# A change to a kernel

A Trainium2 kernel in Tile. Each change is traced through the code before it is run; then its result is given, and at the end why.

## The inputs

From the reference program:

~~~python
kernel_name = 'mk_conv_attn_hybrid_d4_conv_nchw96_8ba86c'
~~~

The reference program's inputs, by name, type and shape:

~~~text
x: float32 [4, 96, 64, 64]
L0_conv_ln_g: float32 [2, 96]
L0_conv_ln_b: float32 [2, 96]
L0_conv_in_w: float32 [2, 96, 384]
L0_conv_conv_w: float32 [2, 192, 4]
L0_conv_conv_b: float32 [2, 192]
L0_conv_xproj_w: float32 [2, 192, 38]
L0_conv_dt_w: float32 [2, 6, 192]
L0_conv_dt_b: float32 [2, 192]
L0_conv_A_log: float32 [2, 192, 16]
L0_conv_Dp: float32 [2, 192]
L0_conv_out_w: float32 [2, 192, 96]
L0_conv_gp_w: float32 [96, 96]
L0_conv_gp_b: float32 [96]
L0_conv_fus_w: float32 [96, 192]
L0_conv_fus_b: float32 [96]
L0_conv_bn_g: float32 [96]
L0_conv_bn_b: float32 [96]
L1_conv_conv_w: float32 [96, 1, 7, 7]
L1_conv_conv_b: float32 [96]
L1_conv_ln_g: float32 [96]
L1_conv_ln_b: float32 [96]
L1_conv_w1: float32 [96, 384]
L1_conv_b1: float32 [384]
L1_conv_w2: float32 [384, 96]
L1_conv_b2: float32 [96]
L1_conv_layer_scale: float32 [96, 1, 1]
L2_attn_Wqkv: float32 [96, 288]
L2_attn_bqkv: float32 [288]
L2_attn_Wff: float32 [96, 96]
L2_attn_bff: float32 [96]
L2_ffn_W1: float32 [384, 96]
L2_ffn_b1: float32 [384]
L2_ffn_W2: float32 [96, 384]
L2_ffn_b2: float32 [96]
L3_attn_w1: float32 [192, 96]
L3_attn_bn1_gamma: float32 [192]
L3_attn_bn1_beta: float32 [192]
L3_attn_bn1_mean: float32 [192]
L3_attn_bn1_var: float32 [192]
L3_attn_r: float32 [192, 192]
L3_attn_i: float32 [192, 192]
L3_attn_rb: float32 [192]
L3_attn_ib: float32 [192]
L3_attn_w2: float32 [96, 192]
L3_attn_bn2_gamma: float32 [96]
L3_attn_bn2_beta: float32 [96]
L3_attn_bn2_mean: float32 [96]
L3_attn_bn2_var: float32 [96]
L3_ffn_W1: float32 [384, 96]
L3_ffn_b1: float32 [384]
L3_ffn_W2: float32 [96, 384]
L3_ffn_b2: float32 [96]
~~~

## The kernel

This version passes the check below. Parts that the changes do not touch are left out, as marked.

~~~python
from contextlib import ExitStack
import numpy as np
import concourse.bass as bass
import concourse.tile as tile
from concourse import mybir
from concourse.masks import make_identity
F32 = mybir.dt.float32
F16 = mybir.dt.float16
F8 = mybir.dt.float8e5
BF16 = mybir.dt.bfloat16
AF = mybir.ActivationFunctionType
ALU = mybir.AluOpType
PSUM = bass.MemoryType.PSUM
DRAM = bass.MemoryType.DRAM
B, C, HW, L = 4, 96, 64, 4096
NT = B * L
T = 1024
NSC = L // T
MB = 512
EPS = 1e-5
DIN, NST, DTR = 192, 16, 6
HID = 384
N1, N2, NF = 128, 32, 192
# ... lines 24 to 41 left out
class Net:
# ... lines 43 to 57 left out
    def consts(self, ctx):
        tc, nc, ins = self.tc, self.nc, self.ins
        pool = ctx.enter_context(tc.tile_pool(name="const", bufs=1))
# ... lines 61 to 71 left out
        self.center = pool.tile([C, C], F32, name="center")
        nc.vector.tensor_scalar_add(self.center, self.ident[:C, :C], -1.0 / C)
        self.stats = pool.tile([C, NT // MB, 6], F32, name="stats")
        self.osc = pool.tile([C, 1], F32, name="osc")
        self.osh = pool.tile([C, 1], F32, name="osh")
    def layer0(self, dram, scratch):
        tc, nc, ins = self.tc, self.nc, self.ins
        x_in = ins["x"]
        with ExitStack() as ctx:
            cp = ctx.enter_context(tc.tile_pool(name="l0c", bufs=1))
            psum = ctx.enter_context(tc.tile_pool(name="l0p", bufs=2, space=PSUM))
            psum_x = ctx.enter_context(tc.tile_pool(name="l0x", bufs=2, space=PSUM))
            psum_y = ctx.enter_context(tc.tile_pool(name="l0y", bufs=1, space=PSUM))
# ... lines 85 to 90 left out
            def small(rows, cols):
                return psum.tile([128, MB], F32, name="w_ps", tag="ps")[:rows, :cols]
# ... lines 93 to 109 left out
            with tc.tile_pool(name="l0s", bufs=1) as wk:
# ... lines 111 to 116 left out
                rows = wk.tile([C + 1, 2 * 4 * DIN], F32, name="conv_taps")
                for a in range(0, 2 * 4 * DIN, MB):
                    ps = small(C + 1, MB)
                    nc.tensor.matmul(ps, one, row[:, a : a + MB], start=True, stop=True)
                    nc.scalar.copy(rows[:, a : a + MB], ps)
                rows = rows.rearrange("p (i k d) -> p i k d", i=2, k=4)
# ... lines 123 to 125 left out
                for i in range(2):
                    nc.vector.tensor_scalar_mul(aug[:, :C], self.ident[:C, :C], self.v(f"ln_g{i}"))
                    nc.vector.tensor_copy(aug[:, C:], self.v(f"ln_b{i}"))
                    ps = small(C + 1, HID)
                    nc.tensor.matmul(ps, aug, in_w[:, i], start=True, stop=True)
                    for k in range(4):
                        nc.vector.tensor_mul(
                            w_x[:, i, :, k, :],
                            ps[:, :DIN].rearrange("p (h c) -> p h c", h=2),
                            rows[:, i, k].rearrange("p (h c) -> p h c", h=2),
# ... lines 136 to 144 left out
                for h in range(2):
                    ps = small(C, C)
                    nc.tensor.matmul(ps, owt[:, h * C : (h + 1) * C], fus[:, 0, :], start=True, stop=True)
                    nc.vector.tensor_copy(fo[:, h, :], ps)
            wk = ctx.enter_context(tc.tile_pool(name="l0w", bufs=1))
# ... lines 150 to 158 left out
            xd = dram.tile([C, B, T], F32, name="xd")
            halves = [slice(a, a + MB) for a in range(0, T, MB)]
            AHEAD = 3
            def tile_ps(rows=C):
                return psum.tile([128, MB], F32, name="ps", tag="ps")[:rows]
# ... lines 164 to 169 left out
            def global_pool():
# ... lines 171 to 179 left out
                ps = small(C, B)
                nc.tensor.matmul(ps, gpw, pool4, start=True, stop=True)
                gp = cp.tile([C, B], F32, name="gp")
                nc.scalar.activation(gp, ps, AF.Relu, scale=1.0 / L, bias=self.v("gp_b"))
                yield
                ps = small(C, B)
# ... lines 186 to 192 left out
            def first_stage(k):
                b, s, i = items[k]
                m = made[k]
                steps = {}
                def at_slot(t):
                    def keep(f):
                        steps.setdefault(t - 24, []).append(f)
# ... lines 200 to 208 left out
                def _():
                    m["ps"] = [tile_ps(), tile_ps()]
                    for at, ps in zip(halves, m["ps"]):
                        nc.tensor.matmul(ps, self.center, m["xn"][:, at], start=True, stop=True)
                @at_slot(-5)
                def _():
                    m["sq"] = wk.tile([C, T], F32, name="sq", tag="sq")
                    for at, ps in zip(halves, m["ps"]):
                        nc.scalar.activation(m["sq"][:, at], ps, AF.Square)
                        nc.scalar.copy(n[:C, 3 + at.start : 3 + at.stop], ps)
                @at_slot(-4)
                def _():
                    m["ps"] = [tile_ps(), tile_ps()]
# ... lines 222 to 235 left out
                def conv(o, at):
# ... lines 237 to 241 left out
                    m["xc", o, at.start] = ps
                def evict(o, at):
                    nc.scalar.copy(m["xc"][:, o, at], m["xc", o, at.start])
                units = [(o, at) for o in range(2) for at in halves]
                for t, unit in enumerate(units):
                    at_slot(t - 1)(lambda unit=unit: conv(*unit))
                    if t == 0:
                        at_slot(0)(lambda: m.update(xc=wk.tile([C, 2, T], F32, name="xc", tag="xc", bufs=2)))
                    at_slot(t)(lambda unit=unit: evict(*unit))
                @at_slot(3)
                def _():
                    nc.scalar.activation(m["xc"], m["xc"], AF.Silu)
# ... lines 254 to 257 left out
                def _():
                    m["ps"] = [tile_ps(128), tile_ps(128)]
                    for at, ps in zip(halves, m["ps"]):
                        for h in range(2):
                            nc.tensor.matmul(
                                ps[:nb], xproj[:, i, h], m["xc"][:, h, at], start=h == 0, stop=h == 1
                            )
                @at_slot(7)
                def _():
                    for at, ps in zip(halves, m["ps"]):
                        nc.scalar.copy(r3[:32, at], ps[:32])
                        nc.scalar.copy(dbl[:nb, at], ps[:nb])
                    cd = m["cd"] = dram.tile([2 * NST, T], F32, name="cd", tag="cd", bufs=2)
# ... lines 271 to 274 left out
                def next_part(r):
                    rows = slice(32 * r + 32, 32 * r + 64)
                    for at, ps in zip(halves, m["ps"]):
                        nc.scalar.copy(r3[rows, at], ps[rows])
# ... lines 279 to 282 left out
                    m["ps"] = [tile_ps(), tile_ps()]
                    for at, ps in zip(halves, m["ps"]):
                        nc.tensor.matmul(ps, dtw[:, i, h * C : (h + 1) * C], dbl[:, at], start=True, stop=True)
                def dt_out(h):
                    if h == 0:
                        m["delta"] = wk.tile([C, 2, T], F32, name="delta", tag="delta")
                    for at, ps in zip(halves, m["ps"]):
                        nc.scalar.copy(m["delta"][:, h, at], ps)
# ... lines 291 to 299 left out
                    m["ps"] = [tile_ps(), tile_ps()]
# ... lines 301 to 303 left out
                def z_out(o):
                    if o == 0:
                        m["z"] = wk.tile([C, 2, T], F32, name="z", tag="z", bufs=2)
                    for at, ps in zip(halves, m["ps"]):
                        nc.scalar.copy(m["z"][:, o, at], ps)
# ... lines 309 to 313 left out
                def _():
                    m["dd"], m["ud"] = [], []
                    for h in range(2):
                        d = dram.tile([C, T], F32, name=f"dd{h}", tag=f"dd{h}", bufs=2)
                        nc.sync.dma_start(d, m["delta"][:, h])
                        m["dd"].append(d)
                def du(h):
                    u = wk.tile([C, T], F32, name="du", tag="du")
                    nc.gpsimd.tensor_mul(u, m["delta"][:, h], m["xc"][:, h])
                    d = dram.tile([C, T], F32, name=f"ud{h}", tag=f"ud{h}", bufs=2)
# ... lines 324 to 341 left out
                return steps
# ... lines 343 to 360 left out
            half = [(0, 0), (0, 1), (0, 2), (3, 0), (1, 0), (1, 1), (1, 2), (3, 1), (2, 0), (2, 1), (3, 2), (2, 2)]
            order = [(h, g, j) for h in range(2) for g, j in half]
# ... lines 363 to 370 left out
            def rep(m):
                k, t = divmod(m, NTL)
# ... lines 373 to 376 left out
            def exp(m):
                k, t = divmod(m, NTL)
# ... lines 379 to 386 left out
            def times_b(m):
                k, t = divmod(m, NTL)
# ... lines 389 to 391 left out
            def scan(m, x, u):
                k, t = divmod(m, NTL)
                b, s, i = items[k]
                h, g, j = order[t]
                if on_pool(m):
                    u = made[k].pop(("u", t))
# ... lines 398 to 402 left out
                nc.vector.tensor_tensor_scan(hs[:, 1:], made[k].pop(("da", t)), u, 0.0 if s == 0 else st, ALU.mult, ALU.add)
            def times_c(m):
                k, t = divmod(m, NTL)
                hs = made[k]["hs", t]
                nc.gpsimd.tensor_mul(hs[:, :T], hs[:, 1:], made[k]["crep", order[t][1]])
            def keep_state(m):
                k, t = divmod(m, NTL)
                b, s, i = items[k]
                col = column(t)
                if s < NSC - 1:
                    nc.scalar.copy(state[:, b, i, col : col + 1], made[k]["hs", t][:, T:])
            def start_y(k, h):
                y = made[k]["y"] = psum_y.tile([C, T], F32, name="y", tag="y")
                mm(y, dp[:, items[k][2], h], made[k]["xc"][:, h])
# ... lines 417 to 430 left out
            def project(k):
                b, s, i = items[k]
                x, z = made[k]["x"], made[k]["z"]
                for at in halves:
                    ps = made[k]["out", at.start] = tile_ps()
                    nc.tensor.matmul(ps, fus[:, 0] if i else self.ident[:C, :C], x[:, at], start=True, stop=False)
                    for h in range(2):
                        w = fo[:, h] if i else out_w[:, 0, h]
                        nc.tensor.matmul(ps, w, z[:, h, at], start=False, stop=h == 1)
            def finish(k):
                b, s, i = items[k]
                o = wk.tile([C, T], F32, name="o", tag="sq")
                a = b * L + s * T
                for at in halves:
                    ps = made[k]["out", at.start]
                    if i == 0:
                        nc.scalar.copy(o[:, at], ps)
# ... lines 448 to 454 left out
            with tc.manual_schedule(engines=engines):
# ... lines 456 to 458 left out
                for m in range(first, last + 8):
                    k, t = divmod(m, NTL)
                    if 0 <= m < last:
                        scan(m, *xu)
                    if 0 <= m + 1 < last:
                        if on_pool(m + 1):
                            exp(m + 1)
                        elif on_pool(m):
# ... lines 467 to 475 left out
                    for k0 in range(max(k - 1, 0), min(k + 1, len(items))):
                        for h0 in range(2):
                            at, o = m - 24 * k0 - 12 * h0, 12 * h0
                            if at == 4:
                                start_y(k0, h0)
# ... lines 481 to 487 left out
                            if at == 14:
                                gate(k0, h0)
                            if at == 13 and h0 == 1:
                                made[k0]["x"] = load_x(*items[k0])
                            if at == 16 and h0 == 1:
                                project(k0)
                            if at == 17 and h0 == 1:
# ... lines 495 to 506 left out
    def consts2(self, wk, small):
# ... lines 508 to 516 left out
        ps = small(128, 4)
# ... lines 518 to 533 left out
        self.ffn = {}
        for k in ("f2", "f3"):
            a = wk.tile([C, HID], F32, name="w1raw", tag="raww1")
            nc.sync.dma_start(a, ins[f"{k}_w1"])
            w1 = pool.tile([C, HID], F8, name=f"{k}w1q")
            nc.vector.tensor_copy(w1, a, saturate=False)
            a = wk.tile([128, 3, C], F32, name="w2raw", tag="raww2")
            nc.sync.dma_start(a, ins[f"{k}_w2"])
            w2 = pool.tile([128, 3, C], F8, name=f"{k}w2q")
            nc.vector.tensor_copy(w2, a, saturate=False)
            b1 = pool.tile([128, 3], F32, name=f"{k}b1q")
            b2 = pool.tile([C, 1], F32, name=f"{k}b2q")
            for b, src in ((b1, self.v128(f"{k}_b1", 0, 3)), (b2, self.v(f"{k}_b2"))):
                q = wk.tile(list(b.shape), F8, name="bq", tag=f"bq{b.shape[0]}{k}")
                nc.vector.tensor_copy(q, src, saturate=False)
                nc.vector.tensor_copy(b, q)
            self.ffn[k] = (w1, w2, b1, b2)
        self.a_w1 = load("a_w1", [C + 1, NF])
        rows = wk.tile([C + 1, 4, NF], F32, name="bn1_rows")
        nc.sync.dma_start(rows, ins["bn1_rows"].partition_broadcast(C + 1))
        s1 = wk.tile([C + 1, NF], F32, name="bn1_s")
        nc.scalar.activation(s1, rows[:, 3, :], AF.Sqrt, bias=self.eps[: C + 1])
        nc.vector.reciprocal(s1, s1)
        nc.vector.tensor_mul(s1, s1, rows[:, 0, :])
        nc.vector.tensor_mul(self.a_w1[:C], self.a_w1[:C], s1[:C])
        shift = wk.tile([C + 1, NF], F32, name="bn1_b")
        nc.vector.tensor_mul(shift, s1, rows[:, 2, :])
        nc.vector.tensor_sub(self.a_w1[C:], rows[C:, 1, :], shift[C:])
# ... lines 562 to 564 left out
        self.b2 = pool.tile([C, 1], F32, name="bn2_b")
        nc.vector.tensor_mul(self.b2, self.s2, self.v("m2"))
        nc.vector.tensor_sub(self.b2, self.v("be2"), self.b2)
# ... lines 568 to 572 left out
        for half in range(2):
            ps = small(C, C)
            nc.tensor.matmul(ps, raw[:, half * C : (half + 1) * C], gain, start=True, stop=True)
            nc.vector.tensor_copy(self.a_w2[:, half], ps)
        self.dft1 = load("dft1", [N1, 2 * 65])
# ... lines 578 to 580 left out
    def layer1(self, scratch, t):
        tc, nc, ins = self.tc, self.nc, self.ins
        NR = L // 128
        GC = 4
        engines = {mybir.EngineType.PE, mybir.EngineType.DVE, mybir.EngineType.Activation, mybir.EngineType.Pool}
        with ExitStack() as ctx:
            xpool = ctx.enter_context(tc.tile_pool(name="l1x", bufs=1))
            xt = xpool.tile([128, C, B, NR + 4], F32, name="xt")
            cb = xpool.tile([C, 1], F32, name="cb")
            with (
                tc.manual_schedule(engines=engines),
                tc.tile_pool(name="l1a", bufs=1) as wk,
                tc.tile_pool(name="l1ap", bufs=1, space=PSUM) as psum,
            ):
                for at in (slice(0, 2), slice(NR + 2, NR + 4)):
                    nc.gpsimd.memset(xt[:, :, :, at], 0.0)
                def tokens(b, s):
                    at = slice(b * L + s * T, b * L + (s + 1) * T)
# ... lines 599 to 604 left out
                def turn(b, s):
                    for h in range(2):
                        ps = psum.tile([128, 4, C], F32, name="xt_ps", tag="xt", bufs=4)
                        for d in range(4):
                            a = b * L + s * T + (4 * h + d) * 128
# ... lines 610 to 614 left out
                        else:
                            nc.scalar.copy(dst, ps)
# ... lines 617 to 622 left out
                ps = psum.tile([128, 4, C], F32, name="cb_ps", tag="xt", bufs=4)[:C, 0, :1]
                nc.tensor.matmul(ps, self.center, self.v("c_b"), start=True, stop=True)
# ... lines 625 to 635 left out
                def small(rows, cols):
                    ps = psum.tile([128, 4, C], F32, name="w_ps", tag="xt", bufs=4)
                    return ps.rearrange("p a c -> p (a c)")[:rows, :cols]
                x2 = [outer(0)]
                for g in range(C // GC):
                    if g == 8:
                        self.consts2(wk, small)
# ... lines 643 to 645 left out
                    ps = psum.tile([128, GC, B, NR], F32, name="cv_ps", tag="cv", bufs=4)
# ... lines 647 to 656 left out
                    else:
                        nc.scalar.copy(dst, ps)
            wk = ctx.enter_context(tc.tile_pool(name="l1w", bufs=1))
            psum = ctx.enter_context(tc.tile_pool(name="l1p", bufs=1, space=PSUM))
            acc, sq, xc, g = {}, {}, {}, {}
            def back(i):
                ps = psum.tile([C, 4, 128], F32, name="tp_ps", tag="tp")
                b, r = divmod(4 * i, NR)
# ... lines 665 to 668 left out
            def centered(i):
                ps = psum.tile([C, MB], F32, name="xc_ps", tag="ln", bufs=2)
                nc.tensor.matmul(ps, self.center, acc.pop(i), start=True, stop=True)
                sq[i] = wk.tile([C, MB], F32, name="sq", tag="sq", bufs=6)
                nc.scalar.activation(sq[i], ps, AF.Square, bias=cb)
                xc[i] = wk.tile([C, MB], F32, name="xc", tag="xc", bufs=9)
                nc.vector.tensor_scalar_add(xc[i], ps, cb)
            def normed(i):
                ps = psum.tile([C, MB], F32, name="v_ps", tag="ln", bufs=2)
                nc.tensor.matmul(ps, self.ones, sq.pop(i), start=True, stop=True)
                rs = wk.tile([C, MB], F32, name="rs", tag="rs", bufs=3)
                nc.scalar.activation(rs, ps, AF.Ln, scale=1.0 / C, bias=self.eps[:C])
                nc.scalar.activation(rs, rs, AF.Exp, scale=-0.5)
                nc.gpsimd.tensor_mul(xc[i], xc[i], rs)
            def hidden(i):
                g[i] = wk.tile([128, 3, MB], F32, name="g", tag="g", bufs=3)
                n = xc.pop(i)
                for m in range(3):
                    ps = psum.tile([128, MB], F32, name="g_ps", tag="g", bufs=4)
                    nc.tensor.matmul(ps, self.c_w1[:, m * 128 : (m + 1) * 128], n, start=True, stop=True)
                    nc.scalar.activation(g[i][:, m, :], ps, AF.Gelu, bias=self.c_b1[:, m : m + 1])
            def out(i):
                ps = psum.tile([C, MB], F32, name="m_ps", tag="m")
                for m in range(3):
                    nc.tensor.matmul(ps, self.c_w2[:, m, :], g[i][:, m, :], start=m == 0, stop=m == 2)
                g.pop(i)
                td = t[:, i * MB : (i + 1) * MB]
                nc.vector.scalar_tensor_tensor(td, ps, self.c_b2, td, ALU.add, ALU.add)
            n = NT // MB
            with tc.manual_schedule(engines=engines):
                for i in range(4):
                    back(i)
                    if i:
                        centered(i - 1)
                centered(3)
                for i in range(0, n, 4):
                    nc.scalar.preload_act_table_set(ACT_EXP_LN)
                    more = i + 4 < n
                    for d in range(4):
                        normed(i + d)
                        if more:
                            back(i + 4 + d)
                    hidden(i)
                    for d in range(4):
                        if more:
                            centered(i + 4 + d)
                        if d < 3:
                            hidden(i + d + 1)
                        out(i + d)
    def norm_steps(self, t, wk, psum):
# ... lines 719 to 726 stand in the diff
            ps = psum.tile([C, MB], F32, name="v_ps", tag="v")
            nc.tensor.matmul(ps, self.ones, sq.pop(i), start=True, stop=True)
            r = rs[i] = wk.tile([C, MB], F32, name="rs", tag="rs", bufs=3)
            nc.scalar.activation(r, ps, AF.Ln, scale=1.0 / C, bias=self.eps[:C])
            nc.scalar.activation(r, r, AF.Exp, scale=-0.5)
# ... lines 732 to 748 stand in the diff
                nc.gpsimd.memset(h[C:], 1.0)
                hs.append(h)
            ht, gram, g = {}, {}, {}
            def block(i):
                b, s = divmod(i, NB)
                return hs[b % 2][:, s * MB : (s + 1) * MB]
            def turn(i):
                h = block(i)
                ps = psum.tile([128, 4, C + 1], F32, name="ht_ps", tag="ht")
                for d in range(4):
                    nc.tensor.matmul(
                        ps[:, d], h[:, d * 128 : (d + 1) * 128], self.ident[: C + 1, : C + 1], start=True, stop=True
                    )
                ht[i] = wk.tile([128, 4, C + 1], F32, name="ht", tag="hts", bufs=2)
                nc.scalar.copy(ht[i], ps)
            def products(i):
                b, s = divmod(i, NB)
                if s == 0:
                    gram[b] = psum.tile([C + 1, C + 1], F32, name="gram", tag="gram")
                h = ht.pop(i)
                for d in range(4):
                    nc.tensor.matmul(
                        gram[b], h[:, d], h[:, d], start=s == 0 and d == 0, stop=s == NB - 1 and d == 3
                    )
            def small(w, x, rows, name):
                ps = psum.tile([C + 1, C], F32, name="small_ps", tag="small")[:rows]
                nc.tensor.matmul(ps, w, x, start=True, stop=True)
                r = wk.tile([C + 1, C], F32, name=name, tag=name)[:rows]
                return r, ps
            def weights(b):
                m = {}
                def one():
                    m["g"] = wk.tile([C + 1, C + 1], F32, name="grams", tag="grams")
                    nc.scalar.copy(m["g"], gram.pop(b))
                def two():
                    m["p"], ps = small(m["g"], self.wkv[:, :C], C + 1, "gk")
                    nc.scalar.copy(m["p"], ps)
                def three():
                    m["m"], ps = small(self.wkv[:, C:], m["p"], C, "kv")
                    nc.vector.tensor_mul(m["m"], ps, self.mask)
                def four():
                    m["w"], ps = small(m["m"], self.wff, C, "mw")
                    nc.scalar.copy(m["w"], ps)
                def five():
                    g[b], ps = small(self.wqt, m["w"], C + 1, "g")
                    nc.scalar.copy(g[b], ps)
                return [one, two, three, four, five]
            def out(i):
                ps = psum.tile([C, MB], F32, name="o_ps", tag="o")
# ... lines 798 to 812 stand in the diff
                        steps = weights((j - 4) // NB)
                else:
                    for f in steps[:1]:
                        f()
                    steps = steps[1:]
                if 0 <= j - 3 < n:
                    turn(j - 3)
# ... lines 820 to 830 stand in the diff
            wk = ctx.enter_context(tc.tile_pool(name=f"{k}w", bufs=2))
            psum = ctx.enter_context(tc.tile_pool(name=f"{k}p", bufs=1, space=PSUM))
# ... lines 833 to 882 stand in the diff
        units = [(b, half) for b in range(B) for half in range(2)]
        its = [(u, g) for u in range(len(units)) for g in range(0, CG, G)]
        with ExitStack() as ctx:
# ... lines 886 to 893 stand in the diff
            def misc(rows):
                return pln.tile([128, MB], F32, name="m_ps", tag="m", bufs=2)[:rows]
            def norm1(b, a, kept):
                ps = misc(C)
                x = t[:, b * L + a : b * L + a + MB]
                nc.tensor.matmul(ps, self.ones, x, start=True, stop=True)
                nc.vector.scalar_tensor_tensor(h[:C, a : a + MB], ps, -1.0 / C, x, ALU.mult, ALU.add)
                kept[a] = wk.tile([C, MB], F32, name="ln_sq", tag="sq", bufs=2)
                nc.scalar.activation(kept[a], h[:C, a : a + MB], AF.Square)
# ... lines 903 to 909 stand in the diff
            def norm(b):
                kept = {}
                steps = [lambda a=a: norm1(b, a, kept) for a in range(0, L, MB)]
                steps2 = [lambda a=a: norm2(a, kept) for a in range(0, L, MB)]
                order = steps[:1]
# ... lines 915 to 934 stand in the diff
                for d in range(G):
                    a = d % 3 * 2 * K1
                    nc.tensor.matmul(ps[:, d // 3, a : a + 2 * K1], hh[u][:, g + d], self.dft1, start=True, stop=True)
                pp = []
                for k in range(2):
                    p = wk.tile([128, G, 2, K1], F32, name=f"p{k}", tag=f"p{k}")
                    nc.vector.tensor_mul(
                        p.rearrange("p (a g) r k -> p a g (r k)", a=2),
                        ps[:, :, : 6 * K1].rearrange("p a (g k) -> p a g k", g=3),
                        self.twid[:, k : k + 1, None, :].to_broadcast([128, 2, 3, 2 * K1]),
                    )
                    pp.append(p)
                f[i] = wk.tile([128, 2, G, K1], F32, name="f", tag="f", bufs=2)
                for r in range(2):
                    nc.gpsimd.tensor_add(f[i][:, r], pp[0][:, :, r, :], pp[1][:, :, 1 - r, :])
            def over_n2(i):
                u, g = its[i]
                cg = units[u][1] * CG + g
                fr, fi = (f[i][:, r].rearrange("p g k -> p (g k)") for r in range(2))
                f.pop(i)
                xr, xi = (pln.tile([128, MB], F32, name=f"x{r}_ps", tag=f"x{r}")[:, : G * K1] for r in "ri")
                nc.tensor.matmul(xi, bc, fi, start=True, stop=False)
                nc.tensor.matmul(xi, nbs, fr, start=False, stop=True)
                nc.tensor.matmul(xr, bc, fr, start=True, stop=False)
                nc.tensor.matmul(xr, bs, fi, start=False, stop=True)
                ec = wk.tile([128, 2, G, K1], F32, name="ec", tag="ec")
                coef = self.v128("id", 0, 96).rearrange("p (k g) -> p k g", k=2)[:, :, cg : cg + G]
                nc.vector.tensor_mul(
                    ec,
                    xi.rearrange("p (o g k) -> p o g k", o=1, g=G).to_broadcast([128, 2, G, K1]),
                    coef[:, :, :, None].to_broadcast([128, 2, G, K1]),
                )
                v = av[i] = wk.tile([128, 4, G, K1], F32, name="av", tag="av", bufs=2)
                for d in range(G):
                    at = slice(d * K1, (d + 1) * K1)
                    for k, (w, bias) in enumerate((("rd", "rb"), ("id", "ib"))):
                        nc.scalar.activation(
                            v[:, k, d], xr[:, at], AF.Identity, scale=self.v128(w, cg + d), bias=self.v128(bias, cg + d)
                        )
                nc.gpsimd.tensor_add(v[:, 2:4], v[:, 0:2], ec)
                nc.gpsimd.tensor_sub(v[:, 0:2], v[:, 0:2], ec)
            def fold(i):
                u, g = its[i]
                v = av.pop(i)
                nc.scalar.activation(v[:, 1:3], v[:, 1:3], AF.Relu)
                z = zz[i] = wk.tile([128, G, 3, K1 - 1], F32, name="zz", tag="zz", bufs=2)
                if g == 0:
                    z64[u] = wk.tile([128, 2, CG], F32, name="z64", tag="z64", bufs=2)
                for k, (one, two, op) in enumerate(((0, 2, ALU.add), (3, 1, ALU.subtract))):
                    nc.vector.scalar_tensor_tensor(
                        z[:, :, 1 + k], v[:, one, :, : K1 - 1], 0.0, v[:, two, :, : K1 - 1], ALU.max, op
                    )
                    nc.vector.scalar_tensor_tensor(
                        z64[u][:, k, g : g + G], v[:, one, :, K1 - 1], 0.0, v[:, two, :, K1 - 1], ALU.max, op
                    )
                nc.scalar.mul(z[:, :, 0], z[:, :, 2], -1.0)
            def over_k2(i):
                u, g = its[i]
                z = zz.pop(i)
                if g == 0:
                    bt[u] = wk.tile([N1, N2, C], F32, name="bt", tag="bt", bufs=2)
                for e in range(0, G, 3):
                    ps = pln.tile([N1, 3, 128], F32, name="i1_ps", tag="i1", bufs=2)
                    for d in range(3):
                        zd = z[:, e + d].rearrange("p k m -> p (k m)")
                        nc.tensor.matmul(ps[:, d], zd[:, 64:], bc, start=True, stop=False)
                        nc.tensor.matmul(ps[:, d], zd[:, :128], bs, start=False, stop=True)
                    nc.scalar.copy(
                        bt[u].rearrange("p n (g c) -> p g n c", c=4)[:, g + e : g + e + 3],
                        ps.rearrange("p g (n c) -> p g n c", c=4),
                    )
            def row64(u):
                ps = misc(CG)[:, :128]
                for k in range(2):
                    nc.tensor.matmul(ps, z64[u][:, k], self.dft64[:, k], start=k == 0, stop=k == 1)
                r = wk.tile([CG, N2, 4], F32, name="r64", tag="r64", bufs=2)
                nc.scalar.copy(r, ps.rearrange("p (n c) -> p n c", c=4))
                d = dram.tile([1, N2 * C], F32, name="d64", tag="d64", bufs=2)
# ... lines 1013 to 1019 stand in the diff
                    nc.tensor.matmul(ps[:, d], bt[u][:, n + d], gt[:, d], start=True, stop=True)
                kept[u, n] = wk.tile([C, MB], F32, name="ys", tag="ys", bufs=2)
                nc.scalar.copy(kept[u, n], ps.rearrange("p n a -> p (n a)"))
            def w2(u, n, kept):
                b, half = units[u]
                ps = misc(C)
                nc.tensor.matmul(ps, self.a_w2[:, half, :], kept.pop((u, n)), start=True, stop=True)
                ps = ps.rearrange("p (n a) -> p n a", n=4)
                td = ft[b][:, n : n + 4]
                if half == 0:
                    nc.vector.scalar_tensor_tensor(td, ps, self.b2, td, ALU.add, ALU.add)
                else:
# ... lines 1032 to 1040 stand in the diff
                    main, fill = [], []
                    ub, k = divmod(j - 2 * PER, PER)
                    if j < len(its):
                        main.append(lambda j=j: over_n1(j))
                    blocks = [(ub, n) for n in (8 * k, 8 * k + 4)] if 0 <= ub < len(units) else []
                    if 2 <= j < len(its) + 2:
                        main.append(lambda j=j: fold(j - 2))
                    if blocks:
                        main.append(lambda: over_k1(*blocks[0], kept))
                    if 1 <= j < len(its) + 1:
                        main.append(lambda j=j: over_n2(j - 1))
                    if blocks:
                        main.append(lambda: (w2(*blocks[0], kept), over_k1(*blocks[1], kept)))
                    if 3 <= j < len(its) + 3:
                        main.append(lambda j=j: over_k2(j - 3))
                    if blocks:
                        main.append(lambda: w2(*blocks[1], kept))
# ... lines 1058 to 1071 stand in the diff
                        take = -(-len(fill) // left)
                        for f1 in fill[:take]:
                            f1()
                        fill, left = fill[take:], left - 1
def build(tc, ins, out):
    net = Net(tc, ins, out)
    with ExitStack() as ctx:
        dram = ctx.enter_context(tc.tile_pool(name="dram", bufs=1, space=DRAM))
        scratch = dram.tile([C, NT], F32, name="scratch")
        net.consts(ctx)
        net.layer0(dram, scratch)
        net.pool2 = ctx.enter_context(tc.tile_pool(name="const2", bufs=1))
# ... lines 1084 to 1092 stand in the diff
def _constants():
    f32 = np.float32
    p, k = np.arange(128), np.arange(C)
    sel_b = np.stack([(k[:, None] % 32 == 4 * g + p[None] // 32) for g in range(4)], 1)
    sel_r = (p[:, None] % 32 == p[None, :32]).astype(f32)
    part = np.zeros((C, 2, C))
    for r in range(2):
        for q in range(r + 1, 3):
            part[32 * r : 32 * r + 32, r, 32 * q : 32 * q + 32] = -np.eye(32)
    mask = ((k[:, None] // 16 == k[None] // 16) * 0.25).astype(f32)
    a, k1 = np.arange(N1), np.arange(65)
    th = 2 * np.pi * np.outer(a, k1) / N1
    dft1 = np.concatenate([np.cos(th), -np.sin(th)], 1) / 64
    th = 2 * np.pi * np.outer(np.repeat(np.arange(N2), 4), k1) / L
    tre, tim = np.cos(th), -np.sin(th)
    twid = np.stack([np.concatenate([tre, tre], 1), np.concatenate([tim, -tim], 1)], 1)
    m = np.arange(N2)
    th = 2 * np.pi * np.outer(m, m) / N2
    eye = np.eye(4)
    bc, bs = np.kron(np.cos(th), eye), np.kron(np.sin(th), eye)
    dft2 = np.concatenate([-bs, bc, bs], 1)
    th = np.pi * np.outer(2 * m + 1, m) / N2
    dft64 = np.stack([np.kron(np.cos(th), eye), np.kron(-np.sin(th), eye)], 1)
    k1 = np.arange(64)
    tok = 32 * a[None] + m[:, None]
    th = 2 * np.pi * (k1[:, None, None] * tok[None] % L) / L
    idft = np.concatenate([np.cos(th), -np.sin(th)], 0) / 64
    idft[64] = (1 - 2 * (a % 2)) / 64
    idft[[0, 64]] /= 2
    return {
        "sel_b": sel_b.astype(f32),
        "part": part.astype(f32),
        "sel_r": sel_r,
        "mask": mask,
        "dft1": dft1.astype(f32),
        "twid": twid.astype(f32),
        "dft2": dft2.astype(f32),
        "dft64": dft64.astype(f32),
        "idft": idft.astype(f32),
    }
def _bands(w):
    y, x = np.meshgrid(np.arange(2), np.arange(HW), indexing="ij")
    y, x = y.reshape(-1), x.reshape(-1)
    dx = x[:, None] - x[None] + 3
    bands = np.zeros((C, 4, 128, 128), np.float32)
    for k, pairs in enumerate(((-1,), (0,), (1,), (-2, 2))):
        for j in pairs:
            dy = 2 * j + y[:, None] - y[None] + 3
# ... lines 1141 to 1143 left out
def _lay_out(i):
# ... lines 1145 to 1155 left out
    v96 |= {"c_b": c["conv_b"], "c_ln_g": c["ln_g"], "c_ln_b": c["ln_b"], "c_b2": c["b2"], "c_ls": c["layer_scale"]}
# ... lines 1157 to 1161 left out
    for k, v in (("c_b1", c["b1"]), ("f2_b1", f["L2_ffn_b1"]), ("f3_b1", f["L3_ffn_b1"])):
# ... lines 1163 to 1171 left out
    arrays = {
        "x": f["x"].reshape(B, C, L),
# ... lines 1174 to 1185 left out
        "c_w1": c["w1"],
        "c_w2": c["w2"].reshape(3, 128, C).transpose(1, 0, 2),
# ... lines 1188 to 1192 left out
        "a_w1": np.concatenate([a["w1"].T, np.zeros((1, NF), np.float32)], 0),
        "a_w2": a["w2"],
    }
    for k in ("f2", "f3"):
        w = f"L{k[1]}_ffn_"
# ... lines 1198 to 1201 left out
def kernel(**inputs):
# ... lines 1203 to 1210 left out
    out = nc.dram_tensor("out", (B, C, L), F32, kind="ExternalOutput").ap()
# ... lines 1212 to 1215 left out
~~~

## The check

Each version is built for the chip and then run in the instruction-level simulator with its race detector on. The run must end, and the outputs must be finite and agree with the reference within bounds. A version can fail by a data race, a semaphore race, a deadlock, NaN or inf, wrong values, a read of memory that it has not written, or a refusal by the build. The simulator fills memory that was never written with NaN and refuses most reads of bytes that still belong to an earlier tile. Tile gives a tile its slot at its first write; tiles of one tag take their slots in the order in which the code first writes them, while other ready work may be reordered; a deadlock over slots is found when the kernel is built. The race detector takes semaphore waits and drains, with what follows from them, as order. Queue order serves between TensorE's matmuls and transposes, except in the row-tile case below; on another engine it does not order a compute instruction's write after an earlier compute instruction's read, whatever the distance. It also counts as data races, when nothing orders them, two engines on one PSUM bank and 32-partition quadrant, reads included; two matmuls from different row tiles of one tiling mode into one bank and quadrant; and two Pool instructions in which different Q7 cores both read or both write the same 16 partitions, the cores being counted from each operand's start partition. A wait on an engine's compute instruction covers its earlier compute instructions. Most reads of SBUF or PSUM bytes last written under another tensor's name are refused, padding included.

## Change 1, to the kernel above

~~~diff
--- before.py
+++ after.py
@@ -719,8 +719,9 @@
         nc = self.nc
         xc, sq, rs = {}, {}, {}
         def center(i):
+            a = i * MB % NT
             xc[i] = psum.tile([C, MB], F32, name="xc_ps", tag="xc", bufs=3)
-            nc.tensor.matmul(xc[i], self.center, t[:, i * MB : (i + 1) * MB], start=True, stop=True)
+            nc.tensor.matmul(xc[i], self.center, t[:, a : a + MB], start=True, stop=True)
             sq[i] = wk.tile([C, MB], F32, name="sq", tag="sq", bufs=3)
             nc.scalar.activation(sq[i], xc[i], AF.Square)
         def scale(i):
@@ -732,17 +733,19 @@
         def norm(i, out, **kw):
             nc.vector.tensor_mul(out, xc.pop(i), rs.pop(i), **kw)
         return center, scale, norm
-    def attention(self, t):
+    def layer2(self, t, h3):
         tc, nc = self.tc, self.nc
         NB = L // MB
         n = B * NB
         engines = {mybir.EngineType.PE, mybir.EngineType.DVE, mybir.EngineType.Activation, mybir.EngineType.Pool}
         with ExitStack() as ctx:
-            wk = ctx.enter_context(tc.tile_pool(name="atw", bufs=1))
-            psum = ctx.enter_context(tc.tile_pool(name="atp", bufs=1, space=PSUM))
+            wk = ctx.enter_context(tc.tile_pool(name="l2w", bufs=1))
+            psum = ctx.enter_context(tc.tile_pool(name="l2p", bufs=1, space=PSUM))
             tc.keep_in_program_order(nc.scalar.preload_act_table_set(ACT_EXP_LN))
             ctx.enter_context(tc.manual_schedule(engines=engines))
             center, scale, norm = self.norm_steps(t, wk, psum)
+            hidden, project, xq = self.ffn_steps("f2", t, wk, psum, ("ht", "gram", "small", "o"))
+            nc.gpsimd.memset(h3[C:], 1.0)
             hs = []
             for k in range(2):
                 h = wk.tile([C + 1, L], F32, name=f"h{k}")
@@ -798,15 +801,20 @@
                 nc.tensor.matmul(ps, g[i // NB], block(i), start=True, stop=True)
                 td = t[:, i * MB : (i + 1) * MB]
                 nc.vector.scalar_tensor_tensor(td, ps, self.v("bff"), td, ALU.add, ALU.add)
-            lag = NB + 4
+            lag = NB + 3
             steps = []
-            for j in range(n + lag + 4):
-                if 0 <= j - 1 < n:
+            for j in range(2 * n + NB + 2):
+                if 0 <= j - 1 < 2 * n + NB:
                     scale(j - 1)
-                if j < n:
+                if j < 2 * n + NB:
                     center(j)
-                if 0 <= j - 2 < n:
-                    norm(j - 2, block(j - 2)[:C])
+                i = j - 2
+                if 0 <= i < n:
+                    norm(i, block(i)[:C])
+                elif n <= i < 2 * n:
+                    norm(i, xq(i - n), saturate=False)
+                elif i >= 2 * n:
+                    norm(i, h3[:C, (i - 2 * n) * MB : (i - 2 * n + 1) * MB])
                 if 0 <= j - 4 < n:
                     products(j - 4)
                     if (j - 4) % NB == NB - 1:
@@ -820,11 +828,47 @@
                 for f in steps[:2]:
                     f()
                 steps = steps[2:]
-                if 0 <= j - 4 - lag + 1 < n:
-                    out(j - 4 - lag + 1)
-    def qffn(self, t, k, out=None):
+                if 0 <= j - 4 - lag < n:
+                    out(j - 4 - lag)
+                if 0 <= j - n - 5 < n:
+                    project(j - n - 5)
+                if 0 <= j - n - 3 < n:
+                    hidden(j - n - 3)
+    def ffn_steps(self, k, t, wk, psum, tags, out=None):
+        nc = self.nc
+        w1, w2, b1, b2 = self.ffn[k]
+        x, hq = {}, {}
+        def xq(i):
+            x[i] = wk.tile([C, MB], F8, name="xq", tag="xq", bufs=2)
+            return x[i]
+        def hidden(i):
+            xi = x.pop(i)
+            q = hq[i] = wk.tile([128, 3, MB], F8, name="hq", tag="hq", bufs=3)
+            for m in range(3):
+                ps = psum.tile([128, MB], F32, name="h_ps", tag=tags[m])
+                nc.tensor.matmul(ps, w1[:, m * 128 : (m + 1) * 128], xi, start=True, stop=True)
+                y = wk.tile([128, MB], F16, name="y", tag="y", bufs=4)
+                nc.scalar.copy(y, ps)
+                y2 = wk.tile([128, MB], F16, name="y2", tag="y2", bufs=4)
+                nc.vector.tensor_scalar(y2, y, b1[:, m : m + 1], 0.0, ALU.add, ALU.max)
+                nc.gpsimd.tensor_copy(q[:, m, :], y2, saturate=False)
+        def project(i):
+            ps = psum.tile([C, MB], F32, name="y_ps", tag=tags[3])
+            q = hq.pop(i)
+            for m in range(3):
+                nc.tensor.matmul(ps, w2[:, m, :], q[:, m], start=m == 0, stop=m == 2)
+            z = wk.tile([C, MB], F16, name="z", tag="z", bufs=2)
+            nc.vector.tensor_copy(z, ps)
+            z2 = wk.tile([C, MB], F16, name="z2", tag="z2", bufs=2)
+            nc.vector.tensor_scalar_add(z2, z, b2)
+            td = t[:, i * MB : (i + 1) * MB]
+            nc.gpsimd.tensor_add(td, td, z2)
+            if out is not None:
+                b, s = divmod(i, L // MB)
+                nc.sync.dma_start(out[b, :, s * MB : (s + 1) * MB], td)
+        return hidden, project, xq
+    def qffn(self, t, k, out):
         tc, nc = self.tc, self.nc
-        w1, w2, b1, b2 = self.ffn[k]
         n = NT // MB
         engines = {mybir.EngineType.PE, mybir.EngineType.DVE, mybir.EngineType.Activation, mybir.EngineType.Pool}
         with ExitStack() as ctx:
@@ -833,50 +877,19 @@
             tc.keep_in_program_order(nc.scalar.preload_act_table_set(ACT_EXP_LN))
             ctx.enter_context(tc.manual_schedule(engines=engines))
             center, scale, norm = self.norm_steps(t, wk, psum)
-            xq, hq = {}, {}
-            def normed(i):
-                xq[i] = wk.tile([C, MB], F8, name="xq", tag="xq")
-                norm(i, xq[i], saturate=False)
-            def hidden(i):
-                x = xq.pop(i)
-                q = hq[i] = wk.tile([128, 3, MB], F8, name="hq", tag="hq")
-                for m in range(3):
-                    ps = psum.tile([128, MB], F32, name="h_ps", tag="h", bufs=3)
-                    nc.tensor.matmul(ps, w1[:, m * 128 : (m + 1) * 128], x, start=True, stop=True)
-                    y = wk.tile([128, MB], F16, name="y", tag="y", bufs=4)
-                    if m < 2:
-                        nc.scalar.copy(y, ps)
-                    else:
-                        nc.vector.tensor_copy(y, ps)
-                    y2 = wk.tile([128, MB], F16, name="y2", tag="y2", bufs=4)
-                    nc.vector.tensor_scalar(y2, y, b1[:, m : m + 1], 0.0, ALU.add, ALU.max)
-                    nc.gpsimd.tensor_copy(q[:, m, :], y2, saturate=False)
-            def project(i):
-                ps = psum.tile([C, MB], F32, name="y_ps", tag="y")
-                q = hq.pop(i)
-                for m in range(3):
-                    nc.tensor.matmul(ps, w2[:, m, :], q[:, m], start=m == 0, stop=m == 2)
-                z = wk.tile([C, MB], F16, name="z", tag="z")
-                nc.vector.tensor_copy(z, ps)
-                z2 = wk.tile([C, MB], F16, name="z2", tag="z2")
-                nc.vector.tensor_scalar_add(z2, z, b2)
-                td = t[:, i * MB : (i + 1) * MB]
-                nc.gpsimd.tensor_add(td, td, z2)
-                if out is not None:
-                    b, s = divmod(i, L // MB)
-                    nc.sync.dma_start(out[b, :, s * MB : (s + 1) * MB], td)
-            for j in range(n + 4):
+            hidden, project, xq = self.ffn_steps(k, t, wk, psum, ("h0", "h1", "h2", "y"), out)
+            for j in range(n + 5):
                 if 0 <= j - 1 < n:
                     scale(j - 1)
                 if j < n:
                     center(j)
                 if 0 <= j - 2 < n:
-                    normed(j - 2)
-                if 0 <= j - 4 < n:
-                    project(j - 4)
+                    norm(j - 2, xq(j - 2), saturate=False)
+                if 0 <= j - 5 < n:
+                    project(j - 5)
                 if 0 <= j - 3 < n:
                     hidden(j - 3)
-    def fourier(self, dram, t):
+    def fourier(self, dram, t, h):
         tc, nc, ins = self.tc, self.nc, self.ins
         CG, G, K1 = 24, 6, 65
         PER = CG // G
@@ -886,8 +899,6 @@
             wk = ctx.enter_context(tc.tile_pool(name="fw", bufs=1))
             pln = ctx.enter_context(tc.tile_pool(name="fp", bufs=1, space=PSUM))
             self.tc.keep_in_program_order(nc.scalar.preload_act_table_set(ACT_EXP_LN))
-            h = wk.tile([C + 1, L], F32, name="h")
-            nc.gpsimd.memset(h[C:], 1.0)
             nbs, bc, bs = (self.dft2[:, k * 128 : (k + 1) * 128] for k in range(3))
             hh, bt, z64, f, x, av, zz = {}, {}, {}, {}, {}, {}, {}
             ft = [t[:, b * L : (b + 1) * L].rearrange("p (a n) -> p n a", n=N2) for b in range(B)]
@@ -903,7 +914,7 @@
             def norm2(a, kept):
                 ps = misc(C)
                 nc.tensor.matmul(ps, self.ones, kept.pop(a), start=True, stop=True)
-                rs = wk.tile([C, MB], F32, name="ln_rs", tag="rs", bufs=2)
+                rs = wk.tile([C, MB], F32, name="ln_rs", tag="rs")
                 nc.scalar.activation(rs, ps, AF.Ln, scale=1.0 / C, bias=self.eps[:C])
                 nc.scalar.activation(rs, rs, AF.Exp, scale=-0.5)
                 nc.gpsimd.tensor_mul(h[:C, a : a + MB], h[:C, a : a + MB], rs)
@@ -915,20 +926,19 @@
                 for one, two in zip(steps[1:], steps2):
                     order += [one, two]
                 return order + steps2[-1:]
-            def w1(u, n):
+            def w1(b, n):
                 if n == 0:
-                    hh[u] = wk.tile([N1, CG, N2, 4], F32, name="hh", tag="hh", bufs=2)
-                half = units[u][1]
-                ps = misc(N1)[:, : 4 * C].rearrange("p (n c) -> p n c", n=4)
-                for d in range(4):
-                    nc.tensor.matmul(
-                        ps[:, d, :], h[:, n + d :: N2], self.a_w1[:, half * C : (half + 1) * C], start=True, stop=True
+                    for half in range(2):
+                        hh[2 * b + half] = wk.tile([N1, CG, N2, 4], F32, name="hh", tag="hh", bufs=3)
+                ps = misc(N1)[:, : 4 * C].rearrange("p (n c) -> p n c", n=2)
+                for d in range(2):
+                    nc.tensor.matmul(ps[:, d, :], h[:, n + d :: N2], self.a_w1, start=True, stop=True)
+                for half in range(2):
+                    nc.scalar.activation(
+                        hh[2 * b + half][:, :, n : n + 2, :].rearrange("p g n c -> p n g c"),
+                        ps[:, :, half * C : (half + 1) * C].rearrange("p n (g c) -> p n g c", c=4),
+                        AF.Relu,
                     )
-                nc.scalar.activation(
-                    hh[u][:, :, n : n + 4, :].rearrange("p g n c -> p n g c"),
-                    ps.rearrange("p n (g c) -> p n g c", c=4),
-                    AF.Relu,
-                )
             def over_n1(i):
                 u, g = its[i]
                 ps = pln.tile([128, 2, MB], F32, name="s1_ps", tag="s1")
@@ -1013,7 +1023,7 @@
                 nc.sync.dma_start(d.rearrange("o (n g c) -> g (o n) c", n=N2, c=4), r)
                 nc.sync.dma_start(bt[u][64:65].rearrange("p n c -> p (n c)"), d)
             def over_k1(u, n, kept):
-                gt = wk.tile([N1, 4, N1], F32, name="gt", tag="gt", bufs=3)
+                gt = wk.tile([N1, 4, N1], F32, name="gt", tag="gt", bufs=2)
                 nc.sync.dma_start(gt, ins["idft"][:, n : n + 4])
                 ps = misc(C).rearrange("p (n a) -> p n a", n=4)
                 for d in range(4):
@@ -1032,9 +1042,7 @@
                     nc.vector.tensor_add(td, td, ps)
             engines = {mybir.EngineType.PE, mybir.EngineType.DVE, mybir.EngineType.Activation, mybir.EngineType.Pool}
             with tc.manual_schedule(engines=engines):
-                for f0 in norm(0):
-                    f0()
-                for n in range(0, N2, 4):
+                for n in range(0, N2, 2):
                     w1(0, n)
                 kept = {}
                 for j in range(len(its) + 12):
@@ -1058,14 +1066,13 @@
                     u, k = divmod(j, PER)
                     if (j - 7) % PER == 0 and 0 <= (j - 7) // PER < len(units):
                         fill.append(lambda j=j: row64((j - 7) // PER))
-                    if u + 1 < len(units):
+                    if u + 2 < len(units):
+                        b = u // 2 + 1
                         if u % 2 == 0:
-                            fill += [lambda n=n: w1(u + 1, n) for n in (8 * k, 8 * k + 4)]
-                        elif k < 3:
-                            steps = norm(units[u + 1][0]) if k == 0 else steps
-                            fill += steps[6 * k : 6 * k + 6]
+                            steps = norm(b) if k == 0 else steps
+                            fill += steps[4 * k : 4 * k + 4]
                         else:
-                            fill += [lambda n=n: w1(u + 1, n) for n in range(0, N2, 4)]
+                            fill += [lambda b=b, n=n: w1(b, n) for n in range(8 * k, 8 * k + 8, 2)]
                     left = len(main)
                     for f0 in main:
                         f0()
@@ -1084,9 +1091,10 @@
         tp = ctx.enter_context(tc.tile_pool(name="t", bufs=1))
         t = tp.tile([C, NT], F32, name="t")
         net.layer1(scratch, t)
-        net.attention(t)
-        net.qffn(t, "f2")
-        net.fourier(dram, t)
+        with tc.tile_pool(name="h3", bufs=1) as hp:
+            h = hp.tile([C + 1, L], F32, name="h")
+            net.layer2(t, h)
+            net.fourier(dram, t, h)
         net.qffn(t, "f3", out)
 def _halves(a):
     return np.ascontiguousarray(np.moveaxis(a.reshape(2, C, *a.shape[1:]), 0, 1))
~~~

### Trace

1. Hunks in order.
   - `center` wraps its column with `a = i * MB % NT`.
   - `attention` becomes `layer2(t, h3)`. It adds `ffn_steps("f2", ...)` on PSUM tags `ht, gram, small, o`, a memset of `h3[C:]`, and a unit loop over 2n+NB = 72 units.
   - `lag` goes from 12 to 11, with `out(j - 4 - lag)`. `project` and `hidden` are appended to each trip.
   - `qffn` uses the same steps on tags `h0, h1, h2, y`, with project one trip later.
   - `fourier` takes `h` from outside. `rs` drops from 2 bufs to the pool's 1, and `gt` from 3 to 2. `w1` runs per batch with two `hh` tiles (bufs 3). norm(0) is removed and the fill schedule is new.
   - `build` opens pool `h3`.

2. Column wrap. L = 4096, MB = 512, n = 32, NB = 8, NT = 16384. Units 0..31 give a = 0..15872, units 32..63 repeat that, and units 64..71 give 0..3584. Every slice stays inside `t`.

3. Data order over `t`. `out(i)` runs at j = i+15 and `center(32+i)` at j = i+32, so the attention result is written 17 trips earlier. `project(i)` runs at j = i+37 and `center(64+i)` at j = i+64. The last trip is j = 73: norm(71) writes h3 block 7, and project(31) fell at j = 68. Tile tracks these as dependencies on `t`. No unit is lost.

4. PSUM count. layer2 has xc 3, v 1, ht 1, gram 1, small 1, o 1 = 8 banks. `qffn` has xc 3, v 1, h0..h2 3, y 1 = 8. A `[128, 512]` fp32 tile is 2048 bytes, exactly one bank. Both fit.

5. FFN rings. `xq(i)` is written at j = i+34 and read by hidden(i) at j = i+35, after xq(i+1) has been allocated. Two live tiles meet `bufs=2`. `hq(i)` is written at j = i+35 and read at j = i+37 before hidden(i+2) in that trip, so three bufs suffice.

6. Do the shared tags meet attention work that is still running? The last turn is j = 34 (turn(31)) and the last products is j = 35. hidden(0) is at j = 35, at the end of the trip. At j = 35 `(31) % 8 == 7`, so `steps = weights(3)`. `for f in steps[:2]` then runs one (ACT copies gram[3] out) and two. After that hidden(0) takes ht, gram and small, each with its earlier reader already issued. That trip holds.

7. Trip j = 36. `0 <= j - 4 < n` is 32 < 32, false, so the `else` runs three. Then `steps[:2]` runs four and five. Five is `g[b], ps = small(self.wqt, m["w"], C + 1, "g")` followed by `nc.scalar.copy(g[b], ps)`. The destination is `wk.tile([C + 1, C], F32, name=name, tag=name)` with tag `g` in a pool of `bufs=1`, so g[3] needs the slot of g[2].

8. When is g[2] free? `out(i)` reads `g[i // NB]`, so g[2] is last read by out(23), at j = 23+15 = 38. The ACT copy of five at j = 36 must therefore wait for the PE matmul of out(23), two trips later in program order. Is that harmless? In the version before, trips 36..38 held no `scale` or `center` (both bounded by n) and the loop had no `hidden`, so PE issued only the weight steps and out(21), out(22), out(23). These need DVE to empty `o`, and nothing from ACT behind the copy. PE reached out(23) and freed the slot.

9. The same question for middle batches. five for b falls at j = 8b+13 and out(8b-1) at j = 8b+14. Between them PE has out(8b-2), scale(8b+13), center(8b+14), products(8b+10) and turn(8b+11). scale reads an `sq` made on ACT before five in trip 8b+13. products reads an `ht` copied before five. turn's PSUM tile was emptied by that copy. The xc slot is freed by norm(8b+11), whose `rs` came earlier. None needs an ACT instruction behind the blocked copy, so b = 1 and b = 2 go through.

10. Now b = 3 with the new work. In trip 36, after five, PE has out(21) and then hidden(1) (`0 <= j - n - 3`, 36-35 = 1). Its m = 2 matmul writes `psum.tile([128, MB], F32, name="h_ps", tag=tags[m])` with tag `small`, one buf. The previous holder of `small` is five's ps, whose only reader is the ACT copy into g[3]. So:
   - PE hidden(1), m = 2, waits for the ACT copy of g[3];
   - that copy waits for the g slot, meaning PE out(23) at j = 38;
   - out(23) stands behind hidden(1) on PE.

   The loop closes.

11. Could reordering open it? The loop is under `tc.manual_schedule(engines=engines)` with PE and Activation named, which indicates program order on both. TensorE matmuls also start and complete in program order, as the Trainium skill's TensorE page states; only weight loads are pulled ahead. A second cycle also exists. scale(36)'s `AF.Ln` at j = 37 sits on ACT behind the blocked copy, and scale(37) at j = 38 needs the single `v` bank that Ln empties. scale(37) precedes out(23) in trip 38. Renaming the tag would thus not by itself free PE.

12. `lag`: the old index j-4-12+1 and the new j-4-11 are both j-15. The change of constant moves nothing, so out(23) stays at 38 while the surrounding trips gained ACT-dependent PE work.

13. Remaining places, `fourier`. w1(1, ·) runs at u = 1, k = 0..3, n = 0..30. hh[2] takes the third slot, and hh[3] takes that of hh[0], last read at j = 3. norm(b) has 16 steps, four per k at even u, before w1(b). w1's output is 2 × 192 = 384 fp32 columns, inside one bank. Batch 0 of `h` comes from units 64..71, and row C from the memset in layer2 under the same name.

14. Space: the new 16 KiB `h` lies outside layer2's pool. The total cannot be formed from the printed lines.

15. Weighing: the data order, banks and FFN rings hold. The fault is the single-buffer `g` slot against PE work that now needs ACT in trips 36 to 38. It involves fixed slots and fixed queue order, so it should be met on every schedule that keeps program order, and first at the build. The forecast is a deadlock. The remaining doubt is whether the scheduler may move out(23) forward.

Verdict before the run: it deadlocks (chance of passing: 9 in 100).

### Result

The version deadlocked.

~~~text
DeadlockException: Deadlock detected!
Tile g_18132 (needed by I-18133, InstTensorCopy from kernel.py::797) is waiting for a slot of tag 'g' (without tag= or offset=, a tile's tag is its name) of pool 'l2w' (bufs=1); all of that tag's slots are held by g_17939.
Tile h_ps_18152 (needed by I-18153, InstMatmult from kernel.py::849) is waiting for a slot of tag 'small' of pool 'l2p' (bufs=1); all of that tag's slots are held by small_ps_18130.
If the tiles on a line above must be live at the same time, raise bufs= for their tag or give some of them another tag.
  line 1220, in kernel: with tile.TileContext(nc) as tc:
~~~

## Trying a fix

Steps 7 to 10 of the trace already found this fault. The first line's `g_18132` is g[3], held off by `g_17939`, g[2], which `out(23)` still reads; the second line's `h_ps_18152` is `hidden(1)`'s third tile, held off by five's `small_ps_18130`. A second `g` slot is needed.

~~~diff
--- before.py
+++ after.py
@@ -777,5 +777,5 @@
                 ps = psum.tile([C + 1, C], F32, name="small_ps", tag="small")[:rows]
                 nc.tensor.matmul(ps, w, x, start=True, stop=True)
-                r = wk.tile([C + 1, C], F32, name=name, tag=name)[:rows]
+                r = wk.tile([C + 1, C], F32, name=name, tag=name, bufs=2 if name == "g" else 1)[:rows]
                 return r, ps
             def weights(b):
~~~

With two slots g[3] takes that of g[1], last read by `out(15)` at j = 30, before trip 36. The ACT copy then waits for nothing later in program order, so `small` and the `v` bank of the second cycle both come free. The cost is 384 bytes per partition in `l2w`. The remaining risk is a later fault in `fourier`, whose third `hh` slot adds 12 KiB beside the outer `h`; its total rests on unprinted constants. The rings recounted there close. Chance of passing: 84 in 100.

The patched version passed the check.

The patched version passes, so a second `g` slot cures the deadlock for the check, and the forecast's space worry did not come true; the patched version was not run on a chip. No order is added and no part of the change is given up. The cost is 384 bytes per partition. The other places that the forecast calls closed passed with it, though no run tested any hunk alone.

## Why change 1 failed

The deciding rule is the message's: a tile waits until a slot of its tag is free. The issue order comes from the code.

Before the change the same wait was harmless. With `n` = 32 no scale or center ran in trips 36 to 38, and the loop had no hidden, so PE reached `out(23)` with nothing needed from ACT behind the blocked copy.

On a chip. The build stops while the instructions are being ordered, so no program exists and nothing reaches a chip.

The trace in hindsight. The deciding steps 7, 8 and 10 hold. Step 11 takes program order from the name `manual_schedule`, a guess about the builder. The deadlock fits that guess, and settles step 15's doubt that out(23) might be moved forward. Step 11's second cycle, through the single `v` bank, was not run by itself. It hangs on the same blocked copy, so the patched version, with two `g` slots, does not have it. Step 14 left the space total open; the patched version's pass shows that it fits.

To carry over. When new work is appended to trips that used to be the drain of a pipeline, recheck each tile whose first write waits for its slot until a read in a later trip, whatever its number of buffers: see whether the reading engine now first needs a buffer or a result that the blocked engine must still give.
